# A change to a kernel

A Trainium2 kernel in raw Bass. Each change is traced through the code before it is run; then its result is given, and at the end why.

## The inputs

From the reference program:

~~~python
kernel_name = 'mk_gnn_ffn_d2_gnn_r32_11a4a8'
~~~

The reference program's inputs, by name, type and shape:

~~~text
x: float32 [256, 512]
src: int32 [8448]
dst: int32 [8448]
edge_type_4: int32 [8448]
edge_weight: float32 [8448]
L0_gnn_W: float32 [512, 512]
L0_gnn_b: float32 [512]
L0_gnn_diffusion_weights: float32 [4]
L0_ffn_ln1_g: float32 [512]
L0_ffn_ln1_b: float32 [512]
L0_ffn_Wq: float32 [512, 512]
L0_ffn_bq: float32 [512]
L0_ffn_Wk: float32 [512, 512]
L0_ffn_bk: float32 [512]
L0_ffn_Wv: float32 [512, 512]
L0_ffn_bv: float32 [512]
L0_ffn_Wo: float32 [512, 512]
L0_ffn_bo: float32 [512]
L0_ffn_gate_W: float32 [512, 8]
L0_ffn_gate_b: float32 [8]
L0_ffn_W1: float32 [8, 512, 2048]
L0_ffn_b1: float32 [8, 2048]
L0_ffn_W2: float32 [8, 2048, 512]
L0_ffn_b2: float32 [8, 512]
L1_gnn_W_self: float32 [512, 512]
L1_gnn_b_self: float32 [512]
L1_gnn_W_rel: float32 [4, 512, 512]
L1_gnn_b_rel: float32 [4, 512]
L1_gnn_ln1_g: float32 [512]
L1_gnn_ln1_b: float32 [512]
L1_gnn_ln2_g: float32 [512]
L1_gnn_ln2_b: float32 [512]
L1_gnn_W_ffn1: float32 [512, 1024]
L1_gnn_b_ffn1: float32 [1024]
L1_gnn_W_ffn2: float32 [1024, 512]
L1_gnn_b_ffn2: float32 [512]
L1_ffn_W: float32 [7, 160, 160]
L1_ffn_b: float32 [7, 160]
~~~

## The kernel

This version passes the check below. Parts that the changes do not touch are left out, as marked.

~~~python
from contextlib import ExitStack
import numpy as np
import concourse.bass as bass
from concourse import mybir
ALU = mybir.AluOpType
ACT = mybir.ActivationFunctionType
F32 = mybir.dt.float32
BF16 = mybir.dt.bfloat16
F16 = mybir.dt.float16
I32 = mybir.dt.int32
AX_X = mybir.AxisListType.X
ds = bass.ds
P = 128
N = 256
D = 512
NT = N // P
KD = D // P
H, HD = 8, 64
NE, FF = 8, 2048
NF = FF // P
R = 4
F2 = 2 * D
NF2 = F2 // P
EDGES = 8448
CH = EDGES // P
GC = 3
NG = 24
WD = 32
NW = N // WD
GE, GL = 160, 7
GA, GB = P, GE - P
OPCODE = 27
RESULT = 2
EPS = 1e-5
ROUND = 12582912.0
SLOT = 4096
V_BQ, V_BK, V_BF1, V_GA, V_GB = 0, 4, 8, 16, 22
NV = 28
RA_BV, RA_BO, RA_G, RA_B = range(4)
RB_G1, RB_B1, RB_G2, RB_B2, RB_BF2 = range(5)
M_GATE, M_DW, M_B6 = 0, 8, 12
NM = 16
def build(nc, a):
    with ExitStack() as ctx:
        def sb(name, shape, dt=F32):
            return ctx.enter_context(nc.sbuf_tensor(name, shape, dt))
        def sem(name):
            return ctx.enter_context(nc.semaphore(name))
        ps = ctx.enter_context(nc.psum_tensor("ps", [P, 8, 512], F32))
        ring = sb("ring", [P, 8, SLOT])
        pre = sb("pre", [P, 5 * KD * D])
# ... lines 52 to 54 left out
        rel = sb("rel", [P, NT, N * R])
        iota = sb("iota", [P, N * R], F16)
        ident = sb("ident", [P, P])
        ones = sb("ones", [P, P])
        tri = sb("tri", [P, P])
        rowsA = sb("rowsA", [P, 4, D])
        misc = sb("misc", [P, NM])
        vec = sb("vec", [P, NV])
        ebias = sb("ebias", [P, 2, NF + KD])
        Q0 = 32
# ... lines 65 to 67 left out
        rrow, rsum5 = srow[0:1, :], srow[Q0:Q0 + R + 1, :]
        edge_w = sb("edge_w", [P, NG * GC])
        srcf = sb("srcf", [P, NG * GC])
        dstf = sb("dstf", [P, CH])
        key = sb("key", [P, NG * GC])
        gatew = sb("gatew", [P, KD, NE])
        desc8 = sb("desc8", [P, NE])
# ... lines 75 to 80 left out
        sm = sb("sm", [P, 12, NT])
        g8 = sb("g8", [P, 6, NT, NE])
        cnt = sb("cnt", [1, 2 * NE], I32)
        nib = sb("nib", [P, NT, 4, 16])
        nibm = sb("nibm", [P, NT, 4])
        feat = sb("feat", [P, 2, NT, 3])
        m2 = sb("m2", [P, NT])
        res = sb("res", [P, 2, NT])
        oh16 = sb("oh16", [P, 4, 16])
        def view(base, at, shape, dt=None):
            n = int(np.prod(shape))
            v = base[:, at:at + n]
            if len(shape) == 2:
                v = v.rearrange("p (a b) -> p a b", a=shape[0])
            elif len(shape) == 3:
                v = v.rearrange("p (a b c) -> p a b c", a=shape[0], b=shape[1])
            return v
        KW = KD * D
# ... lines 99 to 102 left out
        B = view(s7, 0, (NT, N))
        S = view(s7, 512, (NT, N))
        A = view(s7, 1024, (NT, N))
        AT = view(s7, 1536, (NT, N))
        A2T = view(s7, 2048, (NT, N))
        PT = view(s7, 2560, (NT, N))
# ... lines 109 to 111 left out
        hidT = view(pre, 0, (NF, N))
        sortT = view(pre, NF * N, (KD, 2 * N))
        outsT = view(pre, NF * N + KD * 2 * N, (KD, 2 * N))
        free = NF * N + 2 * KD * 2 * N
        perm = view(pre, free, (NT, N))
        permT = view(pre, free + 512, (NT, N))
        relrhs = view(pre, free + 1024, (GC, WD * R))
        edge_i = s6[:, 0:3 * CH].bitcast(I32).rearrange("p (a c) -> p a c", a=3)
        srcoh = pre[:, 0:GC * N].rearrange("p (c n) -> p c n", c=GC)
        degt = view(pre, 1024, (1, N))[:, 0, :]
        mask5 = pre[Q0:Q0 + R, 2048:2048 + N * R].rearrange("p (d r) -> p d r", r=R)
        sorted_rows = view(pre, 0, (NT, D))
# ... lines 124 to 129 left out
        GWA = view(ring[:, 5, :], 0, (GL, GE))
        GWB = ring[0:GB, 5, GL * GE:2 * GL * GE].rearrange("p (l n) -> p l n", l=GL)
        GW0 = ring[0:3, 5, 2 * GL * GE:2 * GL * GE + GE]
        UT = view(pre, 0, (KD, R, N))
# ... lines 134 to 142 left out
        slot_in = [sem(f"slot{j}_in") for j in range(8)]
        slot_free = [sem(f"slot{j}_free") for j in range(8)]
        ebias_in = [sem(f"ebias{s}_in") for s in range(2)]
# ... lines 146 to 148 left out
        consts = sem("consts")
# ... lines 150 to 164 left out
        o_done, gate_done, gate_max, gate_exp, route_ready, cum_done, cnt_ready, perm_ready = map(
            sem, ("o_done", "gate_done", "gate_max", "gate_exp", "route_ready", "cum_done", "cnt_ready", "perm_ready"))
        sort_done, sort_ready, permt_done, permt_ready = map(sem, ("sort_done", "sort_ready", "permt_done", "permt_ready"))
        srcoh_built, relrhs_built, win_done, win_added = map(
            sem, ("srcoh_built", "relrhs_built", "win_done", "win_added"))
        deg_done, rel_ready = sem("deg_done"), sem("rel_ready")
        h_done, hid_ready, e2_done, outs_ready = map(sem, ("h_done", "hid_ready", "e2_done", "outs_ready"))
        outst_done, rows_ready, l0ffn_done = map(sem, ("outst_done", "rows_ready", "l0ffn_done"))
        u_done, ut_ready, h1_done = sem("u_done"), sem("ut_ready"), sem("h1_done")
# ... lines 174 to 177 left out
        gdve_ready = [sem(f"gdve{q}_ready") for q in range(2)]
        g_done = sem("g_done")
        out_ready = sem("out_ready")
        block = ctx.enter_context(nc.Block())
        @block.sync
        def _(sp):
            sp.dma_start(x[:], a["x"].rearrange("(t p) d -> p t d", p=P)).then_inc(x_in, 16)
            sp.dma_start(edge_i, a["edges"]).then_inc(edge_in, 16)
            sp.dma_start(edge_w[:, 0:CH], a["edge_w"]).then_inc(edge_in, 16)
            sp.dma_start(W0, a["W0"].rearrange("(k p) n -> p k n", p=P)).then_inc(w0_in, 16)
            for n, w in enumerate((Wq, Wk, Wv, Wo)):
                sp.dma_start(w, a["Wqkvo"][n].rearrange("(k p) n -> p k n", p=P)).then_inc(qkvo_in[n], 16)
            sp.dma_start(gatew[:], a["gate_W"].rearrange("(k p) n -> p k n", p=P)).then_inc(gate_in, 16)
            def load_slot(i, j):
                sp.dma_start(ring[:, j, :], a["experts"][ds(2 * i + j // 4, 1), j % 4].rearrange("a p n -> p (a n)"))\
                    .then_inc(slot_in[j], 16)
            def load_bias(i, s):
                sp.dma_start(ebias[:, s, :], a["expert_b"][ds(2 * i + s, 1)].rearrange("a p n -> p (a n)"))\
                    .then_inc(ebias_in[s], 16)
            for j in range(6):
                load_slot(0, j)
            load_bias(0, 0)
            load_bias(0, 1)
            sp.wait_ge(o_done, NT)
            for j in (6, 7):
                load_slot(0, j)
            with sp.Fori(1, NE // 2) as i:
                for s in range(2):
                    for j in range(4 * s, 4 * s + 3):
                        sp.wait_ge(slot_free[j], i)
                        load_slot(i, j)
                    sp.wait_ge(e2_done, 2 * i + s)
                    load_slot(i, 4 * s + 3)
                    sp.wait_ge(outs_ready, 2 * i + s)
                    load_bias(i, s)
            last = NE // 2
            for j in range(2):
                sp.wait_ge(slot_free[j], last)
            sp.dma_start(Wrel, a["W_rel"].rearrange("r (k p) n -> p r k n", p=P)).then_inc(wrel_in, 16)
            sp.wait_ge(slot_free[2], last)
            sp.dma_start(Wself, a["W_self"].rearrange("(k p) n -> p k n", p=P)).then_inc(wself_in, 16)
            sp.dma_start(rowsB, a["rowsB"][0:4, :].partition_broadcast(P)).then_inc(rowsb_in, 16)
            sp.wait_ge(e2_done, NE)
            sp.dma_start(Wf1, a["W_f1"].rearrange("(k p) n -> p k n", p=P)).then_inc(wf1_in, 16)
            sp.wait_ge(slot_free[4], last)
            sp.dma_start(Wf2, a["W_f2"].rearrange("(k p) n -> p k n", p=P)).then_inc(wf2_in, 16)
            sp.wait_ge(slot_free[5], last)
            sp.dma_start(GWA, a["GW"][0:GL, 0:GA, :].rearrange("l p n -> p l n")).then_inc(gw_in, 16)
            sp.dma_start(GWB, a["GW"][0:GL, GA:GE, :].rearrange("l p n -> p l n")).then_inc(gw_in, 16)
            sp.dma_start(GW0, a["GW0"]).then_inc(gw_in, 16)
            sp.dma_start(rowF2, a["rowsB"][4, :].partition_broadcast(P)).then_inc(rowsb_in, 16)
            sp.wait_ge(out_ready, 1)
            sp.dma_start(a["out"].rearrange("(t p) d -> p t d", p=P), outrow).then_inc(out_done, 16)
            sp.wait_ge(out_done, 16)
        @block.gpsimd
        def _(pool):
            steps = 0
            nc.gpsimd.iota(iota[:], [[1, N * R]], base=0, channel_multiplier=0,
                           allow_small_or_imprecise_dtypes=True).then_inc(consts, 1)
            nc.gpsimd.memset(srcf[:, CH:], 0.0).then_inc(consts, 1)
            nc.gpsimd.memset(key[:, CH:], float(R * (N - 1))).then_inc(consts, 1)
            nc.gpsimd.memset(edge_w[:, CH:], 0.0).then_inc(consts, 1)
            nc.gpsimd.memset(ones[:], 1.0).then_inc(consts, 1)
            nc.gpsimd.memset(nhalf[:], -0.5).then_inc(consts, 1)
            pool.wait_ge(consts, 6)
            nc.gpsimd.memset(rsum5, 1.0).then_inc(consts, 1)
            pool.wait_ge(consts, 7)
            nc.gpsimd.memset(ident[:], 0.0).then_inc(pool_step, 1)
            pool.wait_ge(pool_step, 1)
            nc.gpsimd.affine_select(out=ident[:], in_=ident[:], compare_op=ALU.not_equal, fill=1.0, base=0,
                                    pattern=[[-1, P]], channel_multiplier=1).then_inc(consts, 1)
            pool.wait_ge(consts, 8)
            nc.gpsimd.affine_select(out=tri[:], in_=ones[:], compare_op=ALU.is_gt, fill=0.0, base=0,
                                    pattern=[[1, P]], channel_multiplier=-1).then_inc(consts, 1)
            nc.gpsimd.iota(desc8[:], [[-1, NE]], base=NE, channel_multiplier=0,
                           allow_small_or_imprecise_dtypes=True).then_inc(consts, 1)
            nc.gpsimd.iota(desc16[:], [[0, 4], [-1, 16]], base=16, channel_multiplier=0,
                           allow_small_or_imprecise_dtypes=True).then_inc(consts, 1)
            for n in range(7):
                pool.wait_ge(ln_var, n + 1)
                nc.gpsimd.tensor_scalar(vpe[:], mv[:, :, 1], EPS, None, ALU.add).then_inc(pool_step, 1)
                pool.wait_ge(pool_step, n + 2)
                nc.gpsimd.tensor_tensor(rstd[:], vpe[:], nhalf[:], ALU.pow).then_inc(ln_rstd, 1)
        CONSTS = 11
        @block.scalar
        def _(act):
            act.dma_start(vec[:], a["vec"]).then_inc(small_in, 16)
            act.dma_start(b0row, a["b0"]).then_inc(small_in, 16)
            act.dma_start(biasR, a["biasR"]).then_inc(small_in, 16)
            act.dma_start(misc[:], a["misc"][0, :].partition_broadcast(P)).then_inc(rows_in, 16)
            act.dma_start(rowsA[:], a["rowsA"].partition_broadcast(P)).then_inc(rows_in, 16)
            act.wait_ge(small_in, 48)
            act.wait_ge(k_done, 1)
            for j in range(KD):
                ins = nc.scalar.activation(kT[:, j, :], ps[:, 4 + j // 2, (j % 2) * N:(j % 2 + 1) * N], ACT.Identity,
                                           bias=vec[:, V_BK + j:V_BK + j + 1])
            ins.then_inc(k_ready, 1)
            for h in range(H):
                act.wait_ge(neg_max, h + 1)
                if h >= 2:
                    act.wait_ge(probt_done, h - 1)
                for t in range(NT):
                    ins = nc.scalar.activation(prob[:, h % 2, t, :], ps[:, h % 2, t * N:(t + 1) * N], ACT.Exp,
                                               bias=sm[:, 2 * (h % 2), t:t + 1], accum_out=sm[:, 2 * (h % 2) + 1, t:t + 1])
                ins.then_inc(exp_done, 1)
            act.wait_ge(gate_max, 1)
            for t in range(NT):
                ins = nc.scalar.activation(g8[:, 1, t, :], g8[:, 0, t, :], ACT.Exp, bias=sm[:, 5, t:t + 1],
                                           accum_out=sm[:, 6, t:t + 1])
            ins.then_inc(gate_exp, 1)
            with act.Fori(0, NE // 2) as i:
                for s in range(2):
                    act.wait_ge(ebias_in[s], 16 * i + 16)
                    act.wait_ge(e2_done, 2 * i + s + 1)
                    for f in range(NF):
                        act.wait_ge(h_done, (2 * i + s) * NF + f + 1)
                        nc.scalar.activation(hidT[:, f, :], ps[:, f % 4, 0:N], ACT.Gelu_apprx_tanh,
                                             bias=ebias[:, s, f:f + 1]).then_inc(hid_ready, 1)
            for f in range(NF2):
                act.wait_ge(f1_done, f + 1)
                nc.scalar.activation(hT[:, f, :], ps[:, 4 + f % 4, 0:N], ACT.Gelu,
                                     bias=vec[:, V_BF1 + f:V_BF1 + f + 1]).then_inc(f1_ready, 1)
            for l in range(GL - 1):
                for q in range(2):
                    act.wait_ge(ga_done[q], l + 1)
                    nc.scalar.activation(ghA[:, l % 2, q, :], ps[:, 2 * q, 0:N], ACT.Relu,
                                         bias=vec[:, V_GA + l:V_GA + l + 1]).then_inc(gact_ready[q], 1)
        @block.tensor
        def _(pe):
            mm = nc.tensor.matmul
            def adj_chunk(c, s, **flags):
                pe.wait_ge(adj_built, c + 1)
                for t in range(NT):
                    ins = mm(ps[:, t, 0:N], onehot[:, s, 0, t * P:(t + 1) * P], onehot[:, s, 1, :], **flags)
                ins.then_inc(adj_used, 1)
            def transposes(bank, src, done):
                for k in range(KD):
                    for t in range(NT):
                        at = (k % 2) * N + t * P
                        ins = nc.tensor.transpose(ps[:, bank + k // 2, at:at + P], src[:, t, k * P:(k + 1) * P], ident[:])
                ins.then_inc(done, 1)
            adj_chunk(0, 0, start=True, stop=False)
            adj_chunk(1, 1, start=False, stop=False)
            with pe.Fori(1, CH // 2 - 1) as i:
                adj_chunk(2 * i, 0, start=False, stop=False)
                adj_chunk(2 * i + 1, 1, start=False, stop=False)
            adj_chunk(CH - 2, 0, start=False, stop=False)
            adj_chunk(CH - 1, 1, start=False, stop=True)
            pe.wait_ge(consts, CONSTS)
            pe.wait_ge(b_ready, 1)
            for t in range(NT):
                for u in range(NT):
# ... lines 330 to 374 left out
            ins.then_inc(v_done, 1)
            def scores(h):
                p0, j = HD * (h % 2), h // 2
                if h >= 2:
                    pe.wait_ge(exp_done, h - 1)
                for t in range(NT):
                    ins = mm(ps[:, h % 2, t * N:(t + 1) * N], qT[p0:p0 + HD, j, t * P:(t + 1) * P], kT[p0:p0 + HD, j, :],
                             start=True, stop=True)
                ins.then_inc(score_done, 1)
# ... lines 384 to 438 left out
            for t in range(NT):
                for u in range(NT):
                    ins = nc.tensor.transpose(ps[:, 6, u * N + t * P:u * N + (t + 1) * P], perm[:, t, u * P:(u + 1) * P], ident[:])
            ins.then_inc(permt_done, 1)
            with pe.Fori(0, NG) as g:
                with pe.Fori(0, NW) as w:
                    pe.wait_ge(srcoh_built, g + 1)
                    pe.wait_ge(relrhs_built, g * NW + w + 1)
                    for t in range(NT):
                        for c in range(GC):
                            ins = mm(ps[:, t, 0:WD * R], srcoh[:, c, t * P:(t + 1) * P], relrhs[:, c, :],
                                     start=c == 0, stop=c == GC - 1)
                    ins.then_inc(win_done, 1)
            pe.wait_ge(win_added, NG * NW)
            for c in range(2):
                for t in range(NT):
                    ins = mm(ps[:, c, :], ones[:], rel[:, t, c * 512:(c + 1) * 512], start=t == 0, stop=t == NT - 1)
                ins.then_inc((e2_done, deg_done)[c], 1)
            pe.wait_ge(rel_ready, 1)
            pe.wait_ge(sort_ready, 1)
            pe.wait_ge(permt_ready, 1)
            with pe.Fori(0, NE // 2) as i:
                for s in range(2):
                    e = 2 * i + s
                    off = pe.value_load(cnt[0:1, ds(e, 1)], min_val=0, max_val=N)
                    for f in range(NF):
                        half, fi = divmod(f, NF // 2)
                        q = 4 * s + half
                        if fi == 0:
                            pe.wait_ge(slot_in[q], 16 * i + 16)
                        if f >= 4:
                            pe.wait_ge(hid_ready, e * NF + f - 3)
                        w1 = ring[:, q, :].rearrange("p (k n) -> p k n", k=KD)
                        for k in range(KD):
                            ins = mm(ps[:, f % 4, 0:N], w1[:, k, fi * P:(fi + 1) * P], sortT[:, k, ds(off, N)],
                                     start=k == 0, stop=k == KD - 1)
                        ins.then_inc(h_done, 1)
                    pe.wait_ge(outs_ready, e + 1)
                    for f in range(NF):
                        half, fi = divmod(f, NF // 2)
                        q = 4 * s + 2 + half
                        if fi == 0:
                            pe.wait_ge(slot_in[q], 16 * i + 16)
                        pe.wait_ge(hid_ready, e * NF + f + 1)
                        w2 = ring[:, q, :].rearrange("p (f n) -> p f n", f=NF // 2)
                        for j in range(KD):
                            ins = mm(ps[:, 4 + j, 0:N], w2[:, fi, j * P:(j + 1) * P], hidT[:, f, :],
                                     start=f == 0, stop=f == NF - 1)
                        if f == 0:
                            ins.then_inc(slot_free[4 * s], 1)
                        if f == 1:
                            ins.then_inc(slot_free[4 * s + 1], 1)
                        if f == NF // 2 - 1:
                            ins.then_inc(slot_free[4 * s + 2], 1)
                        if f == NF - 1:
                            ins.then_inc(e2_done, 1)
            pe.wait_ge(outs_ready, NE + 1)
            for u in range(NT):
                for j in range(KD):
# ... lines 498 to 503 left out
                ins.then_inc(l0ffn_done, 1)
            pe.wait_ge(xn_ready, 4)
            transposes(0, xn, xt_done)
            for n in range(2 * KD):
                f, c = divmod(n, 2)
                if n >= 4:
                    pe.wait_ge(ut_ready, n - 3)
# ... lines 511 to 574 left out
        def _(dve):
            V = nc.vector
            steps = [0]
            def link(ins):
                steps[0] += 1
                ins.then_inc(dve_step, 1)
                dve.wait_ge(dve_step, steps[0])
            norms = [0]
            def normalise(src, done=None):
                norms[0] += 1
                for t in range(NT):
# ... lines 586 to 589 left out
                for t in range(NT):
# ... lines 591 to 593 left out
                    else:
                        link(ins)
            def affine(gain, shift, done=None):
                link(V.tensor_tensor(xn[:], xn[:], gain.unsqueeze(1).broadcast_to([P, NT, D]), ALU.mult))
                ins = V.tensor_tensor(xn[:], xn[:], shift.unsqueeze(1).broadcast_to([P, NT, D]), ALU.add)
                if done is not None:
                    ins.then_inc(done, 1)
                else:
                    link(ins)
            dve.wait_ge(edge_in, 32)
            link(V.tensor_copy(srcf[:, 0:CH], edge_i[:, 0, :]))
            link(V.tensor_copy(dstf[:], edge_i[:, 1, :]))
            link(V.tensor_copy(key[:, 0:CH], edge_i[:, 2, :]))
            link(V.scalar_tensor_tensor(key[:, 0:CH], dstf[:], float(R), key[:, 0:CH], ALU.mult, ALU.add))
            dve.wait_ge(consts, CONSTS)
            dve.wait_ge(x_in, 16)
            def adj_chunk(c, s):
                V.tensor_scalar(onehot[:, s, 0, :], iota[:, 0:N], srcf[:, ds(c, 1)], None, ALU.is_equal)
                V.tensor_scalar(onehot[:, s, 1, :], iota[:, 0:N], dstf[:, ds(c, 1)], None, ALU.is_equal).then_inc(adj_built, 1)
            adj_chunk(0, 0)
            adj_chunk(1, 1)
# ... lines 615 to 618 left out
            normalise(x, xn_ready)
            dve.wait_ge(adj_used, CH)
            V.tensor_scalar(B, ps[:, 0:2, 0:N], 1.0, None, ALU.min).then_inc(b_ready, 1)
            dve.wait_ge(b_ready, 1)
            dve.wait_ge(bt_done, 1)
# ... lines 624 to 647 left out
            V.scalar_tensor_tensor(PT, ps[:, 5, :].rearrange("p (t n) -> p t n", t=NT), misc[:, M_DW + 3:M_DW + 4], PT,
                                   ALU.mult, ALU.add).then_inc(pt_ready, 1)
            dve.wait_ge(gt_done, 1)
            V.tensor_copy(rrow, ps[0:1, 2, 0:N])
# ... lines 652 to 668 left out
            def row_max(h):
                dve.wait_ge(score_done, h + 1)
                link(V.tensor_reduce(sm[:, 4, :], ps[:, h % 2, :].rearrange("p (t n) -> p t n", t=NT), AX_X, ALU.max))
                V.tensor_scalar(sm[:, 2 * (h % 2), :], sm[:, 4, :], -1.0, None, ALU.mult).then_inc(neg_max, 1)
                dve.wait_ge(neg_max, h + 1)
# ... lines 674 to 700 left out
            link(V.tensor_reduce(sm[:, 4, :], g8[:, 0], AX_X, ALU.max))
            V.tensor_scalar(sm[:, 5, :], sm[:, 4, :], -1.0, None, ALU.mult).then_inc(gate_max, 1)
            dve.wait_ge(gate_exp, 1)
            link(V.reciprocal(sm[:, 10, :], sm[:, 6, :]))
# ... lines 705 to 715 left out
            dve.wait_ge(cum_done, 1)
            V.tensor_copy(cnt[:], ps[0:1, 5, NT * NE:(NT + 2) * NE]).then_inc(cnt_ready, 1)
            link(V.tensor_tensor(g8[:, 5], g8[:, 3], ps[:, 5, 0:NT * NE].rearrange("p (t e) -> p t e", t=NT), ALU.mult))
            link(V.tensor_reduce(sm[:, 9, :], g8[:, 5], AX_X, ALU.add))
# ... lines 720 to 723 left out
            dve.wait_ge(sort_done, 1)
            V.tensor_copy(sortT[:, :, 0:N], ps[:, 2:4, :].rearrange("p b (k n) -> p (b k) n", k=2)).then_inc(sort_ready, 1)
            dve.wait_ge(permt_done, 1)
            V.tensor_copy(permT, ps[:, 6, :].rearrange("p (u n) -> p u n", u=NT)).then_inc(permt_ready, 1)
            link(V.memset(rel[:], 0.0))
            with dve.Fori(0, NG) as g:
                for c in range(GC):
                    ins = V.tensor_scalar(srcoh[:, c, :], iota[:, 0:N], srcf[:, ds(g * GC + c, 1)], None, ALU.is_equal)
                ins.then_inc(srcoh_built, 1)
                with dve.Fori(0, NW) as w:
                    for c in range(GC):
                        ins = V.tensor_scalar(relrhs[:, c, :], iota[:, ds(w * (WD * R), WD * R)], key[:, ds(g * GC + c, 1)],
                                              edge_w[:, ds(g * GC + c, 1)], ALU.is_equal, ALU.mult)
                    ins.then_inc(relrhs_built, 1)
                    dve.wait_ge(win_done, g * NW + w + 1)
                    part = rel[:, :, ds(w * (WD * R), WD * R)]
                    V.tensor_tensor(part, ps[:, 0:2, 0:WD * R], part, ALU.add).then_inc(win_added, 1)
                    dve.wait_ge(win_added, g * NW + w + 1)
            dve.wait_ge(deg_done, 1)
            sums = ps[:, 0:2, :].rearrange("p c (d r) -> p (c d) r", r=R)
            link(V.tensor_reduce(degt, sums, AX_X, ALU.add))
            link(V.tensor_tensor(mask5, ps[Q0:Q0 + R, 0:2, :].rearrange("p c (d r) -> p (c d) r", r=R),
                                 ident[Q0:Q0 + R, Q0:Q0 + R].unsqueeze(1).broadcast_to([R, N, R]), ALU.mult))
            link(V.tensor_scalar(degt, degt, 1.0, None, ALU.max))
            link(V.reciprocal(degt, degt))
            link(V.tensor_reduce(rsum5[0:R, :], mask5, AX_X, ALU.add))
            link(V.tensor_tensor(rsum5[0:R, :], rsum5[0:R, :], degt[Q0:Q0 + R, :], ALU.mult))
            for t in range(NT):
                v = rel[:, t, :].rearrange("p (d r) -> p d r", r=R)
                ins = V.tensor_tensor(v, v, degt.unsqueeze(2).broadcast_to([P, N, R]), ALU.mult)
            ins.then_inc(rel_ready, 1)
            V.memset(outsT[:], 0.0).then_inc(outs_ready, 1)
            with dve.Fori(0, NE // 2) as i:
                for s in range(2):
                    e = 2 * i + s
                    off = dve.value_load(cnt[0:1, ds(e, 1)], min_val=0, max_val=N)
                    dve.wait_ge(ebias_in[s], 16 * i + 16)
                    dve.wait_ge(e2_done, e + 2)
                    dve.wait_ge(outs_ready, e + 1)
                    for j in range(KD):
                        ins = V.tensor_scalar(outsT[:, j, ds(off, N)], ps[:, 4 + j, 0:N], ebias[:, s, NF + j:NF + j + 1],
                                              None, ALU.add)
                    ins.then_inc(outs_ready, 1)
            dve.wait_ge(outst_done, 1)
            V.tensor_copy(sorted_rows, ps[:, 0:2, :]).then_inc(rows_ready, 1)
            for t in range(NT):
# ... lines 770 to 832 left out
def kernel(**inputs):
# ... lines 834 to 837 left out
    def pad_rows(m):
        return np.concatenate([m, np.zeros((P - m.shape[0], m.shape[1]), m.dtype)], 0)
    def columns(v):
        return v.reshape(-1, P).T
    gb = g["L1_ffn_b"]
    GW = g["L1_ffn_W"].transpose(0, 2, 1)
# ... lines 844 to 872 left out
    for name, v in arrays.items():
        v = c(v)
        sent[f"in_{name}"] = v
        aps[name] = nc.dram_tensor(f"in_{name}", v.shape, mybir.dt.from_np(v.dtype), kind="ExternalInput").ap()
    aps["out"] = nc.dram_tensor("out_0", (N, D), F32, kind="ExternalOutput").ap()
# ... lines 878 to 881 left out
~~~

## The check

Each version is built for the chip and then run in the instruction-level simulator with its race detector on. The run must end, and the outputs must be finite and agree with the reference within bounds. A version can fail by a data race, a semaphore race, a deadlock, NaN or inf, wrong values, a read of memory that it has not written, or a refusal by the build. The simulator fills memory that was never written with NaN and refuses most reads of bytes that still belong to an earlier tile.

## Change 1, to the kernel above

~~~diff
--- before.py
+++ after.py
@@ -27,6 +27,8 @@
 NG = 24
 WD = 32
 NW = N // WD
+GPE = NG // NE
+WIDTHS = (64, 128, 256)
 GE, GL = 160, 7
 GA, GB = P, GE - P
 OPCODE = 27
@@ -68,7 +70,9 @@
         rrow, rsum5 = srow[0:1, :], srow[Q0:Q0 + R + 1, :]
         edge_w = sb("edge_w", [P, NG * GC])
         srcf = sb("srcf", [P, NG * GC])
-        dstf = sb("dstf", [P, CH])
+        dstf = sb("dstf", [P, NG * GC])
+        span = sb("span", [NG * GC, 2])
+        winf = sb("winf", [1, 4, NG])
         key = sb("key", [P, NG * GC])
         gatew = sb("gatew", [P, KD, NE])
         desc8 = sb("desc8", [P, NE])
@@ -81,6 +85,7 @@
         sm = sb("sm", [P, 12, NT])
         g8 = sb("g8", [P, 6, NT, NE])
         cnt = sb("cnt", [1, 2 * NE], I32)
+        win = sb("win", [1, NG + 1], I32)
         nib = sb("nib", [P, NT, 4, 16])
         nibm = sb("nibm", [P, NT, 4])
         feat = sb("feat", [P, 2, NT, 3])
@@ -115,9 +120,10 @@
         free = NF * N + 2 * KD * 2 * N
         perm = view(pre, free, (NT, N))
         permT = view(pre, free + 512, (NT, N))
-        relrhs = view(pre, free + 1024, (GC, WD * R))
+        rowsAf = rowsA[:].rearrange("p a n -> p (a n)")
+        srcoh = [view(rowsAf, b * GC * N, (GC, N)) for b in range(2)]
+        relrhs = [view(rowsAf, 2 * GC * N, (GC, WD * R)), view(pre, free + 1024, (GC, WD * R))]
         edge_i = s6[:, 0:3 * CH].bitcast(I32).rearrange("p (a c) -> p a c", a=3)
-        srcoh = pre[:, 0:GC * N].rearrange("p (c n) -> p c n", c=GC)
         degt = view(pre, 1024, (1, N))[:, 0, :]
         mask5 = pre[Q0:Q0 + R, 2048:2048 + N * R].rearrange("p (d r) -> p d r", r=R)
         sorted_rows = view(pre, 0, (NT, D))
@@ -167,6 +173,9 @@
         sort_done, sort_ready, permt_done, permt_ready = map(sem, ("sort_done", "sort_ready", "permt_done", "permt_ready"))
         srcoh_built, relrhs_built, win_done, win_added = map(
             sem, ("srcoh_built", "relrhs_built", "win_done", "win_added"))
+        dstf_ready = sem("dstf_ready")
+        dstt_done, span_ready, spant_done, win_ready = map(sem, ("dstt_done", "span_ready", "spant_done", "win_ready"))
+        group_built, group_done, group_added = map(sem, ("group_built", "group_done", "group_added"))
         deg_done, rel_ready = sem("deg_done"), sem("rel_ready")
         h_done, hid_ready, e2_done, outs_ready = map(sem, ("h_done", "hid_ready", "e2_done", "outs_ready"))
         outst_done, rows_ready, l0ffn_done = map(sem, ("outst_done", "rows_ready", "l0ffn_done"))
@@ -178,6 +187,15 @@
         gdve_ready = [sem(f"gdve{q}_ready") for q in range(2)]
         g_done = sem("g_done")
         out_ready = sem("out_ready")
+        HB = 3
+        def by_width(eng, n, run):
+            with eng.If(n < WIDTHS[0] + 1):
+                run(WIDTHS[0])
+            with eng.Else():
+                with eng.If(n < WIDTHS[1] + 1):
+                    run(WIDTHS[1])
+                with eng.Else():
+                    run(WIDTHS[2])
         block = ctx.enter_context(nc.Block())
         @block.sync
         def _(sp):
@@ -236,17 +254,18 @@
                            allow_small_or_imprecise_dtypes=True).then_inc(consts, 1)
             nc.gpsimd.memset(srcf[:, CH:], 0.0).then_inc(consts, 1)
             nc.gpsimd.memset(key[:, CH:], float(R * (N - 1))).then_inc(consts, 1)
+            nc.gpsimd.memset(dstf[:, CH:], float(N - 1)).then_inc(consts, 1)
             nc.gpsimd.memset(edge_w[:, CH:], 0.0).then_inc(consts, 1)
             nc.gpsimd.memset(ones[:], 1.0).then_inc(consts, 1)
             nc.gpsimd.memset(nhalf[:], -0.5).then_inc(consts, 1)
-            pool.wait_ge(consts, 6)
+            pool.wait_ge(consts, 7)
             nc.gpsimd.memset(rsum5, 1.0).then_inc(consts, 1)
-            pool.wait_ge(consts, 7)
+            pool.wait_ge(consts, 8)
             nc.gpsimd.memset(ident[:], 0.0).then_inc(pool_step, 1)
             pool.wait_ge(pool_step, 1)
             nc.gpsimd.affine_select(out=ident[:], in_=ident[:], compare_op=ALU.not_equal, fill=1.0, base=0,
                                     pattern=[[-1, P]], channel_multiplier=1).then_inc(consts, 1)
-            pool.wait_ge(consts, 8)
+            pool.wait_ge(consts, 9)
             nc.gpsimd.affine_select(out=tri[:], in_=ones[:], compare_op=ALU.is_gt, fill=0.0, base=0,
                                     pattern=[[1, P]], channel_multiplier=-1).then_inc(consts, 1)
             nc.gpsimd.iota(desc8[:], [[-1, NE]], base=NE, channel_multiplier=0,
@@ -258,7 +277,7 @@
                 nc.gpsimd.tensor_scalar(vpe[:], mv[:, :, 1], EPS, None, ALU.add).then_inc(pool_step, 1)
                 pool.wait_ge(pool_step, n + 2)
                 nc.gpsimd.tensor_tensor(rstd[:], vpe[:], nhalf[:], ALU.pow).then_inc(ln_rstd, 1)
-        CONSTS = 11
+        CONSTS = 12
         @block.scalar
         def _(act):
             act.dma_start(vec[:], a["vec"]).then_inc(small_in, 16)
@@ -285,14 +304,19 @@
                 ins = nc.scalar.activation(g8[:, 1, t, :], g8[:, 0, t, :], ACT.Exp, bias=sm[:, 5, t:t + 1],
                                            accum_out=sm[:, 6, t:t + 1])
             ins.then_inc(gate_exp, 1)
+            act.wait_ge(cnt_ready, 1)
             with act.Fori(0, NE // 2) as i:
                 for s in range(2):
-                    act.wait_ge(ebias_in[s], 16 * i + 16)
-                    act.wait_ge(e2_done, 2 * i + s + 1)
-                    for f in range(NF):
-                        act.wait_ge(h_done, (2 * i + s) * NF + f + 1)
-                        nc.scalar.activation(hidT[:, f, :], ps[:, f % 4, 0:N], ACT.Gelu_apprx_tanh,
-                                             bias=ebias[:, s, f:f + 1]).then_inc(hid_ready, 1)
+                    e = 2 * i + s
+                    n = act.value_load(cnt[0:1, ds(NE + e, 1)], min_val=0, max_val=N)
+                    def gelus(w):
+                        act.wait_ge(ebias_in[s], 16 * i + 16)
+                        act.wait_ge(e2_done, e + 1)
+                        for f in range(NF):
+                            act.wait_ge(h_done, e * NF + f + 1)
+                            nc.scalar.activation(hidT[:, f, 0:w], ps[:, f % HB, 0:w], ACT.Gelu_apprx_tanh,
+                                                 bias=ebias[:, s, f:f + 1]).then_inc(hid_ready, 1)
+                    by_width(act, n, gelus)
             for f in range(NF2):
                 act.wait_ge(f1_done, f + 1)
                 nc.scalar.activation(hT[:, f, :], ps[:, 4 + f % 4, 0:N], ACT.Gelu,
@@ -316,6 +340,14 @@
                         at = (k % 2) * N + t * P
                         ins = nc.tensor.transpose(ps[:, bank + k // 2, at:at + P], src[:, t, k * P:(k + 1) * P], ident[:])
                 ins.then_inc(done, 1)
+            pe.wait_ge(consts, CONSTS)
+            pe.wait_ge(dstf_ready, 1)
+            nc.tensor.transpose(ps[0:NG * GC, 6, 0:P], dstf[:], ident[:]).then_inc(dstt_done, 1)
+            pe.wait_ge(span_ready, 1)
+            for m in range(2):
+                ins = nc.tensor.transpose(ps[0:1, 7, m * NG * GC:(m + 1) * NG * GC], span[:, m:m + 1],
+                                          ident[0:NG * GC, 0:NG * GC])
+            ins.then_inc(spant_done, 1)
             adj_chunk(0, 0, start=True, stop=False)
             adj_chunk(1, 1, start=False, stop=False)
             with pe.Fori(1, CH // 2 - 1) as i:
@@ -323,7 +355,6 @@
                 adj_chunk(2 * i + 1, 1, start=False, stop=False)
             adj_chunk(CH - 2, 0, start=False, stop=False)
             adj_chunk(CH - 1, 1, start=False, stop=True)
-            pe.wait_ge(consts, CONSTS)
             pe.wait_ge(b_ready, 1)
             for t in range(NT):
                 for u in range(NT):
@@ -439,59 +470,85 @@
             for t in range(NT):
                 for u in range(NT):
                     ins = nc.tensor.transpose(ps[:, 6, u * N + t * P:u * N + (t + 1) * P], perm[:, t, u * P:(u + 1) * P], ident[:])
-            ins.then_inc(permt_done, 1)
-            with pe.Fori(0, NG) as g:
-                with pe.Fori(0, NW) as w:
-                    pe.wait_ge(srcoh_built, g + 1)
-                    pe.wait_ge(relrhs_built, g * NW + w + 1)
-                    for t in range(NT):
-                        for c in range(GC):
-                            ins = mm(ps[:, t, 0:WD * R], srcoh[:, c, t * P:(t + 1) * P], relrhs[:, c, :],
-                                     start=c == 0, stop=c == GC - 1)
-                    ins.then_inc(win_done, 1)
-            pe.wait_ge(win_added, NG * NW)
-            for c in range(2):
-                for t in range(NT):
-                    ins = mm(ps[:, c, :], ones[:], rel[:, t, c * 512:(c + 1) * 512], start=t == 0, stop=t == NT - 1)
-                ins.then_inc((e2_done, deg_done)[c], 1)
-            pe.wait_ge(rel_ready, 1)
+                ins.then_inc((e2_done, permt_done)[t], 1)
             pe.wait_ge(sort_ready, 1)
             pe.wait_ge(permt_ready, 1)
+            pe.wait_ge(win_ready, 1)
+            pe.wait_ge(cnt_ready, 1)
+            wide = pe.value_load(win[0:1, NG:NG + 1], min_val=0, max_val=1)
+            with pe.If(wide > 0):
+                with pe.Fori(0, NG) as g:
+                    with pe.Fori(0, NW) as w:
+                        pe.wait_ge(srcoh_built, g + 1)
+                        pe.wait_ge(relrhs_built, g * NW + w + 1)
+                        for t in range(NT):
+                            for c in range(GC):
+                                ins = mm(ps[:, HB, t * WD * R:(t + 1) * WD * R], srcoh[0][:, c, t * P:(t + 1) * P],
+                                         relrhs[0][:, c, :], start=c == 0, stop=c == GC - 1)
+                        ins.then_inc(win_done, 1)
+                pe.wait_ge(win_added, NG * NW)
+            with pe.Else():
+                pe.wait_ge(group_added, 1)
+            def group(e, s, m):
+                n = e * GPE + m
+                b = (s * GPE + m) % 2
+                pe.wait_ge(group_built, n + 1)
+                pe.wait_ge(group_added, n + 1)
+                for t in range(NT):
+                    for c in range(GC):
+                        ins = mm(ps[:, HB, t * WD * R:(t + 1) * WD * R], srcoh[b][:, c, t * P:(t + 1) * P],
+                                 relrhs[b][:, c, :], start=c == 0, stop=c == GC - 1)
+                ins.then_inc(group_done, 1)
             with pe.Fori(0, NE // 2) as i:
                 for s in range(2):
                     e = 2 * i + s
                     off = pe.value_load(cnt[0:1, ds(e, 1)], min_val=0, max_val=N)
-                    for f in range(NF):
-                        half, fi = divmod(f, NF // 2)
-                        q = 4 * s + half
-                        if fi == 0:
-                            pe.wait_ge(slot_in[q], 16 * i + 16)
-                        if f >= 4:
-                            pe.wait_ge(hid_ready, e * NF + f - 3)
-                        w1 = ring[:, q, :].rearrange("p (k n) -> p k n", k=KD)
-                        for k in range(KD):
-                            ins = mm(ps[:, f % 4, 0:N], w1[:, k, fi * P:(fi + 1) * P], sortT[:, k, ds(off, N)],
-                                     start=k == 0, stop=k == KD - 1)
-                        ins.then_inc(h_done, 1)
+                    n = pe.value_load(cnt[0:1, ds(NE + e, 1)], min_val=0, max_val=N)
+                    def hidden(w):
+                        for f in range(NF):
+                            half, fi = divmod(f, NF // 2)
+                            q = 4 * s + half
+                            if fi == 0:
+                                pe.wait_ge(slot_in[q], 16 * i + 16)
+                            if f >= HB:
+                                pe.wait_ge(hid_ready, e * NF + f - HB + 1)
+                            w1 = ring[:, q, :].rearrange("p (k n) -> p k n", k=KD)
+                            for k in range(KD):
+                                ins = mm(ps[:, f % HB, 0:w], w1[:, k, fi * P:(fi + 1) * P], sortT[:, k, ds(off, w)],
+                                         start=k == 0, stop=k == KD - 1)
+                            ins.then_inc(h_done, 1)
+                    def output(w):
+                        for f in range(NF):
+                            half, fi = divmod(f, NF // 2)
+                            q = 4 * s + 2 + half
+                            if fi == 0:
+                                pe.wait_ge(slot_in[q], 16 * i + 16)
+                            pe.wait_ge(hid_ready, e * NF + f + 1)
+                            w2 = ring[:, q, :].rearrange("p (f n) -> p f n", f=NF // 2)
+                            for j in range(KD):
+                                ins = mm(ps[:, 4 + j, 0:w], w2[:, fi, j * P:(j + 1) * P], hidT[:, f, 0:w],
+                                         start=f == 0, stop=f == NF - 1)
+                            if f == 0:
+                                ins.then_inc(slot_free[4 * s], 1)
+                            if f == 1:
+                                ins.then_inc(slot_free[4 * s + 1], 1)
+                            if f == NF // 2 - 1:
+                                ins.then_inc(slot_free[4 * s + 2], 1)
+                            if f == NF - 1:
+                                ins.then_inc(e2_done, 1)
+                    by_width(pe, n, hidden)
+                    with pe.If(wide < 1):
+                        for m in range(GPE):
+                            group(e, s, m)
                     pe.wait_ge(outs_ready, e + 1)
-                    for f in range(NF):
-                        half, fi = divmod(f, NF // 2)
-                        q = 4 * s + 2 + half
-                        if fi == 0:
-                            pe.wait_ge(slot_in[q], 16 * i + 16)
-                        pe.wait_ge(hid_ready, e * NF + f + 1)
-                        w2 = ring[:, q, :].rearrange("p (f n) -> p f n", f=NF // 2)
-                        for j in range(KD):
-                            ins = mm(ps[:, 4 + j, 0:N], w2[:, fi, j * P:(j + 1) * P], hidT[:, f, :],
-                                     start=f == 0, stop=f == NF - 1)
-                        if f == 0:
-                            ins.then_inc(slot_free[4 * s], 1)
-                        if f == 1:
-                            ins.then_inc(slot_free[4 * s + 1], 1)
-                        if f == NF // 2 - 1:
-                            ins.then_inc(slot_free[4 * s + 2], 1)
-                        if f == NF - 1:
-                            ins.then_inc(e2_done, 1)
+                    by_width(pe, n, output)
+            with pe.If(wide < 1):
+                pe.wait_ge(group_added, NG + 1)
+            pe.wait_ge(outs_ready, NE)
+            for c in range(2):
+                for t in range(NT):
+                    ins = mm(ps[:, 4 + c, :], ones[:], rel[:, t, c * 512:(c + 1) * 512], start=t == 0, stop=t == NT - 1)
+            ins.then_inc(deg_done, 1)
             pe.wait_ge(outs_ready, NE + 1)
             for u in range(NT):
                 for j in range(KD):
@@ -504,6 +561,7 @@
                 ins.then_inc(l0ffn_done, 1)
             pe.wait_ge(xn_ready, 4)
             transposes(0, xn, xt_done)
+            pe.wait_ge(rel_ready, 1)
             for n in range(2 * KD):
                 f, c = divmod(n, 2)
                 if n >= 4:
@@ -602,11 +660,25 @@
                     link(ins)
             dve.wait_ge(edge_in, 32)
             link(V.tensor_copy(srcf[:, 0:CH], edge_i[:, 0, :]))
-            link(V.tensor_copy(dstf[:], edge_i[:, 1, :]))
+            V.tensor_copy(dstf[:, 0:CH], edge_i[:, 1, :]).then_inc(dstf_ready, 1)
+            dve.wait_ge(dstf_ready, 1)
             link(V.tensor_copy(key[:, 0:CH], edge_i[:, 2, :]))
-            link(V.scalar_tensor_tensor(key[:, 0:CH], dstf[:], float(R), key[:, 0:CH], ALU.mult, ALU.add))
+            link(V.scalar_tensor_tensor(key[:, 0:CH], dstf[:, 0:CH], float(R), key[:, 0:CH], ALU.mult, ALU.add))
             dve.wait_ge(consts, CONSTS)
             dve.wait_ge(x_in, 16)
+            dve.wait_ge(dstt_done, 1)
+            V.tensor_reduce(span[:, 0:1], ps[0:NG * GC, 6, 0:P], AX_X, ALU.min)
+            V.tensor_reduce(span[:, 1:2], ps[0:NG * GC, 6, 0:P], AX_X, ALU.max).then_inc(span_ready, 1)
+            dve.wait_ge(spant_done, 1)
+            ext = ps[0:1, 7, 0:2 * NG * GC].rearrange("p (m g c) -> p m g c", m=2, c=GC)
+            link(V.tensor_reduce(winf[:, 0, :], ext[:, 0], AX_X, ALU.min))
+            link(V.tensor_reduce(winf[:, 1, :], ext[:, 1], AX_X, ALU.max))
+            link(V.tensor_scalar(winf[:, 0, :], winf[:, 0, :], float(N - WD), None, ALU.min))
+            link(V.tensor_tensor(winf[:, 2, :], winf[:, 1, :], winf[:, 0, :], ALU.subtract))
+            link(V.tensor_reduce(winf[:, 3, 0:1], winf[:, 2, :], AX_X, ALU.max))
+            V.tensor_scalar(win[:, 0:NG], winf[:, 0, :], float(R), None, ALU.mult)
+            V.tensor_scalar(win[:, NG:], winf[:, 3, 0:1], float(WD), None, ALU.is_ge).then_inc(win_ready, 1)
+            dve.wait_ge(win_ready, 1)
             def adj_chunk(c, s):
                 V.tensor_scalar(onehot[:, s, 0, :], iota[:, 0:N], srcf[:, ds(c, 1)], None, ALU.is_equal)
                 V.tensor_scalar(onehot[:, s, 1, :], iota[:, 0:N], dstf[:, ds(c, 1)], None, ALU.is_equal).then_inc(adj_built, 1)
@@ -725,24 +797,68 @@
             V.tensor_copy(sortT[:, :, 0:N], ps[:, 2:4, :].rearrange("p b (k n) -> p (b k) n", k=2)).then_inc(sort_ready, 1)
             dve.wait_ge(permt_done, 1)
             V.tensor_copy(permT, ps[:, 6, :].rearrange("p (u n) -> p u n", u=NT)).then_inc(permt_ready, 1)
-            link(V.memset(rel[:], 0.0))
-            with dve.Fori(0, NG) as g:
+            V.memset(outsT[:], 0.0).then_inc(outs_ready, 1)
+            V.memset(rel[:], 0.0).then_inc(group_added, 1)
+            dve.wait_ge(group_added, 1)
+            wide = dve.value_load(win[0:1, NG:NG + 1], min_val=0, max_val=1)
+            def sources(b, first):
                 for c in range(GC):
-                    ins = V.tensor_scalar(srcoh[:, c, :], iota[:, 0:N], srcf[:, ds(g * GC + c, 1)], None, ALU.is_equal)
-                ins.then_inc(srcoh_built, 1)
-                with dve.Fori(0, NW) as w:
-                    for c in range(GC):
-                        ins = V.tensor_scalar(relrhs[:, c, :], iota[:, ds(w * (WD * R), WD * R)], key[:, ds(g * GC + c, 1)],
-                                              edge_w[:, ds(g * GC + c, 1)], ALU.is_equal, ALU.mult)
-                    ins.then_inc(relrhs_built, 1)
-                    dve.wait_ge(win_done, g * NW + w + 1)
-                    part = rel[:, :, ds(w * (WD * R), WD * R)]
-                    V.tensor_tensor(part, ps[:, 0:2, 0:WD * R], part, ALU.add).then_inc(win_added, 1)
-                    dve.wait_ge(win_added, g * NW + w + 1)
+                    ins = V.tensor_scalar(srcoh[b][:, c, :], iota[:, 0:N], srcf[:, ds(first + c, 1)], None, ALU.is_equal)
+                return ins
+            def weights(b, first, col):
+                for c in range(GC):
+                    ins = V.tensor_scalar(relrhs[b][:, c, :], iota[:, ds(col, WD * R)], key[:, ds(first + c, 1)],
+                                          edge_w[:, ds(first + c, 1)], ALU.is_equal, ALU.mult)
+                return ins
+            def add_window(col):
+                part = rel[:, :, ds(col, WD * R)]
+                return V.tensor_tensor(part, ps[:, HB, 0:NT * WD * R].rearrange("p (t n) -> p t n", t=NT), part, ALU.add)
+            with dve.If(wide > 0):
+                with dve.Fori(0, NG) as g:
+                    sources(0, g * GC).then_inc(srcoh_built, 1)
+                    with dve.Fori(0, NW) as w:
+                        weights(0, g * GC, w * (WD * R)).then_inc(relrhs_built, 1)
+                        dve.wait_ge(win_done, g * NW + w + 1)
+                        add_window(w * (WD * R)).then_inc(win_added, 1)
+                        dve.wait_ge(win_added, g * NW + w + 1)
+            with dve.Else():
+                dve.wait_ge(group_added, 1)
+            dve.wait_ge(cnt_ready, 1)
+            with dve.Fori(0, NE // 2) as i:
+                for s in range(2):
+                    e = 2 * i + s
+                    def build(m):
+                        n, b = e * GPE + m, (s * GPE + m) % 2
+                        col = dve.value_load(win[0:1, ds(n, 1)], min_val=0, max_val=(N - WD) * R)
+                        sources(b, n * GC)
+                        weights(b, n * GC, col).then_inc(group_built, 1)
+                    def add(m):
+                        n = e * GPE + m
+                        col = dve.value_load(win[0:1, ds(n, 1)], min_val=0, max_val=(N - WD) * R)
+                        dve.wait_ge(group_done, n + 1)
+                        dve.wait_ge(group_added, n + 1)
+                        add_window(col).then_inc(group_added, 1)
+                    with dve.If(wide < 1):
+                        build(0)
+                        for m in range(1, GPE):
+                            build(m)
+                            add(m - 1)
+                        add(GPE - 1)
+                    off = dve.value_load(cnt[0:1, ds(e, 1)], min_val=0, max_val=N)
+                    n = dve.value_load(cnt[0:1, ds(NE + e, 1)], min_val=0, max_val=N)
+                    def place(w):
+                        dve.wait_ge(ebias_in[s], 16 * i + 16)
+                        dve.wait_ge(e2_done, e + 2)
+                        dve.wait_ge(outs_ready, e + 1)
+                        for j in range(KD):
+                            ins = V.tensor_scalar(outsT[:, j, ds(off, w)], ps[:, 4 + j, 0:w],
+                                                  ebias[:, s, NF + j:NF + j + 1], None, ALU.add)
+                        ins.then_inc(outs_ready, 1)
+                    by_width(dve, n, place)
             dve.wait_ge(deg_done, 1)
-            sums = ps[:, 0:2, :].rearrange("p c (d r) -> p (c d) r", r=R)
+            sums = ps[:, 4:6, :].rearrange("p c (d r) -> p (c d) r", r=R)
             link(V.tensor_reduce(degt, sums, AX_X, ALU.add))
-            link(V.tensor_tensor(mask5, ps[Q0:Q0 + R, 0:2, :].rearrange("p c (d r) -> p (c d) r", r=R),
+            link(V.tensor_tensor(mask5, ps[Q0:Q0 + R, 4:6, :].rearrange("p c (d r) -> p (c d) r", r=R),
                                  ident[Q0:Q0 + R, Q0:Q0 + R].unsqueeze(1).broadcast_to([R, N, R]), ALU.mult))
             link(V.tensor_scalar(degt, degt, 1.0, None, ALU.max))
             link(V.reciprocal(degt, degt))
@@ -752,18 +868,6 @@
                 v = rel[:, t, :].rearrange("p (d r) -> p d r", r=R)
                 ins = V.tensor_tensor(v, v, degt.unsqueeze(2).broadcast_to([P, N, R]), ALU.mult)
             ins.then_inc(rel_ready, 1)
-            V.memset(outsT[:], 0.0).then_inc(outs_ready, 1)
-            with dve.Fori(0, NE // 2) as i:
-                for s in range(2):
-                    e = 2 * i + s
-                    off = dve.value_load(cnt[0:1, ds(e, 1)], min_val=0, max_val=N)
-                    dve.wait_ge(ebias_in[s], 16 * i + 16)
-                    dve.wait_ge(e2_done, e + 2)
-                    dve.wait_ge(outs_ready, e + 1)
-                    for j in range(KD):
-                        ins = V.tensor_scalar(outsT[:, j, ds(off, N)], ps[:, 4 + j, 0:N], ebias[:, s, NF + j:NF + j + 1],
-                                              None, ALU.add)
-                    ins.then_inc(outs_ready, 1)
             dve.wait_ge(outst_done, 1)
             V.tensor_copy(sorted_rows, ps[:, 0:2, :]).then_inc(rows_ready, 1)
             for t in range(NT):
~~~

### Trace

1. Hunks in order.
- Constants: GPE = 24//8 = 3, WIDTHS (64, 128, 256).
- `dstf` grows from 66 to 72 columns; new `span` [72,2], `winf` [1,4,24], `win` [1,25] int32.
- `srcoh` and `relrhs` become two buffers each, in `rowsA` and `pre`.
- New semaphores dstf_ready, dstt_done, span_ready, spant_done, win_ready, group_built/done/added; HB = 3; `by_width`.
- Pool: one more memset, waits shifted, CONSTS 12.
- Scalar: Gelu at width w, PSUM banks f % 3.
- Tensor: early transposes into banks 6 and 7; window work in bank 3; expert widths; the `deg` matmuls move after the experts, into banks 4 and 5; a `rel_ready` wait moves.
- Vector: window bases, window groups between experts, `place`, degree sums from banks 4:6.

2. Does the consts count still add up? iota 1, srcf 2, key 3, dstf 4, edge_w 5, ones 6, nhalf 7; wait 7; rsum5 8; wait 8; ident 9; wait 9; tri 10, desc8 11, desc16 12. CONSTS = 12 matches.

3. Early transposes. `dstf` columns 0:66 come from the vector copy (dstf_ready), 66:72 from Pool (consts 12), and PE waits for both. Output [72,128] in bank 6 suits an input [128,72]. `span` [72,1] gives [1,72] twice, in bank 7 columns 0:144. PE waits span_ready, which sits on the later of two in-order reduces. PE's next work, `adj_chunk(0, 0)`, waits adj_built, which the vector engine raises only after its bank 7 reads. Closed.

4. Do the windows cover every edge? Base = min(min dst, 224); wide = 1 when max − base ≥ 32. Otherwise dst − base ≤ 31, so 128 columns from 4·base hold every key. Groups 22 and 23 are padding: dst 255, base 224, edge_w 0. Loads are bounded by 224·4 = 896, and 896 + 128 = 1024 is the end of `rel`. `winf` steps are linked; `win` is finished at win_ready.

5. New addresses. In `rowsA` (2048 columns): srcoh[0] 0:768, srcoh[1] 768:1536, relrhs[0] 1536:1920. In `pre` (10240): hidT 0:4096, sortT to 6144, outsT to 8192, perm to 8704, permT to 9216, relrhs[1] 9216:9600. All fit. Whether `rowsA` is read after the windows begin lies in left-out lines, so it is not judged.

6. Window pipeline, narrow case. rel's memset makes group_added 1. Vector order for expert 0: build 0, build 1, add 0, build 2, add 1, add 2. PE group n waits group_built ≥ n+1 and group_added ≥ n+1. Buffers b for n = 0..5 are 0,1,0,1,0,1. Build 2 reuses buffer 0 after add 0 waited group_done 1. A middle trip, n = 12 (e = 4, m = 0): b = 0, and add 11 has already waited group_done 12. Last, n = 23: group_added reaches 25 = NG + 1, the count PE awaits. Bank 3 is written by group n only after add n−1 has finished reading it. The two t halves are consecutive closed groups, so `start` at t = 1 clears bits only after t = 0 is complete, which the Trainium skill's PSUM page permits. Closed.

7. Hidden layer with three banks. At f = 3 PE waits hid_ready ≥ 16e + 1, which is Gelu f = 0, the reader of bank 0. At f = 15 it waits 16e + 13, Gelu f = 12, also bank 0. At the next expert's start all 16 Gelus are done, because `output(w)` waited for 16e + 16. Closed.

8. Counter shift in e2_done. It is now raised first by the t = 0 half of the permutation transposes, so expert e leaves e2_done at e + 2. ACT's e + 1, SP's 2i + s and the vector engine's e + 2 stay consistent. Expert 0's output also has outs_ready ≥ 1 before banks 4:8, after permt_ready for bank 6. Cycle? PE hidden needs ACT; groups need vector builds, which precede `place`; `place` needs PE output. No loop.

9. Do narrow widths leave stale results? Expert e writes off : off + w with w ≥ n, and expert e + 1 overwrites the tail beyond its own offset. Columns w:N are not read by the same expert. The meaning of cnt's second half is set in left-out lines.

10. The moved `deg` matmuls. They write `ps[:, 4 + c, :]`, banks 4 and 5, behind `pe.wait_ge(outs_ready, NE)`. Who reads those banks before? `place` of each expert reads `ps[:, 4 + j, 0:w]`, banks 4 to 7. Values of outs_ready: the memset gives 1, expert 0's place 2, expert 6's place 8, expert 7's place 9. So NE = 8 is met once expert 6 has been placed. PE already waited for exactly 8 before expert 7's own output, `pe.wait_ge(outs_ready, e + 1)` with e = 7. The new wait therefore adds nothing.

11. Could another wait cover expert 7's place? `group_added` ≥ 25 is raised by `add(GPE - 1)`, which precedes `by_width(dve, n, place)` on the vector engine. In the wide case no such wait applies. `outs_ready ≥ NE + 1` stands only after the `deg` loop. The vector engine starts place 7 on e2_done ≥ 9, raised by the last output matmul; PE's very next matmuls are the `deg` ones with `start=t == 0` into bank 4. The write to banks 4 and 5 and the reads of them by place 7 are unordered, on the same bank and quadrants. The Trainium skill's PSUM page calls such a pair a collision that the hardware does not arbitrate, with wrong data for the reader.

12. After that: DVE reads banks 4:6 on deg_done, and PE next writes banks 0:2, which nobody is reading. `rel` scaling follows deg_done, and PE takes rel_ready before the UT matmuls. degt at pre 1024:1280 and mask5 land in hidT, dead by then, since deg_done follows the last output matmul on PE.

13. Weighing: the steps up to the expert loop hold on the printed lines. The certain fault is an unordered PE write against the last expert's vector read in banks 4 and 5, present on every schedule whichever width branch is taken. Wrong values for the last expert's outputs could follow, but the race detector should meet the conflict first. The forecast is a data race.

Verdict before the run: it fails with a data race (chance of passing: 4 in 100).

### Result

The version failed with a data race.

~~~text
PsumBankConflict: PSUM bank conflict (core 0): PE WRITE(ps) and the earlier DVE READ(ps) both use PSUM bank 4, partitions 0-31, and nothing orders them: the earlier instruction is DVE instruction #473 and engine PE is only synchronized with DVE instructions through #472.
Prior Instruction I-4171 : DVE TensorScalarPtr out=[dt.float32@pre_set:R[DVE_tmp_4169][[10240, 128], [1, 64]]] in=[dt.float32@ps_set+2048:[[4096, 128], [1, 64]], dt.float32@ebias_set+36:[[40, 128], [1, 1]]] op0=AluOpType.add reverse0=False op1=AluOpType.bypass reverse1=False apply_transpose=False is_tensor_scalar_addr=False is_scalar_tensor_tensor=False is_tensor_tensor_scan=False negate_second_output=False 
Current Instruction I-2852 :  PE Matmult wait:S[outs_ready]>=8 out=[dt.float32@ps_set+2048:[[4096, 128], [1, 512]]] in=[dt.float32@rel_set:[[2048, 128], [1, 512]], dt.float32@ones_set:[[128, 128], [1, 128]]] start_tensor_calc=True stop_tensor_calc=False tile_size=(128, 128) tile_position=(0, 0) 
~~~

## Trying a fix

Steps 10 and 11 found this fault: the PE Matmult I-2852, waiting only `outs_ready` >= 8, writes bank 4 while DVE #473, the last place's first read, is unordered with it. The wait must count expert 7's place, which raises `outs_ready` to NE + 1.

~~~diff
--- before.py
+++ after.py
@@ -545,5 +545,5 @@
             with pe.If(wide < 1):
                 pe.wait_ge(group_added, NG + 1)
-            pe.wait_ge(outs_ready, NE)
+            pe.wait_ge(outs_ready, NE + 1)
             for c in range(2):
                 for t in range(NT):
~~~

The memset and eight places make `outs_ready` 9 = NE + 1; its last increment follows all four reads of banks 4 to 7, so both `deg` banks are free. Place 7 needs only output matmuls already issued, so no cycle arises. The later wait for 9 becomes redundant. The remaining risk is a fault hidden behind this one, chiefly a later reader of `rowsA` or a bank in left-out lines; the printed lines show none, so a pass is likely. Chance of passing: 88 in 100.

The patched version passed the check.

The run confirms, in the simulator and with no chip run, that the raised wait orders the `deg` matmuls behind expert 7's `place`. It cures the fault; because `place` raises `outs_ready` once, after its four reads, the wait also covers its reads of banks 6 and 7. The forecast's "Place 7 needs only output matmuls already issued" is too narrow: `place` also waits on `ebias_in` and `outs_ready`; neither needs the `deg` matmuls.

## Why change 1 failed

The rule, from the Trainium skill's PSUM page: two engines may not use one bank and quadrant unordered. Before the change the degree matmuls used banks 0 and 1, and `pe.wait_ge(win_added, NG * NW)` put them behind the last vector read there.

A chip could be harmed too: a collision with wrong data for the reader if the accesses meet, or expert 7's sums overwritten before they are read (not run).

The trace in hindsight. Steps 10 and 11 decided it, and they hold. Recounted: CONSTS 12, the buffers in `pre` up to 9600, `group_added` 25, the Gelu wait 16e + 13 and `e2_done` 9 all agree. The patched version's pass settles, only for the simulator and the branches that the run took, the doubt in step 5 about later readers of `rowsA` and in step 9 about the second half of `cnt`. Step 12's claim on banks 0:2 rested partly on left-out lines. Step 9 says too much of expert e + 1: after a 256-wide expert, a 64-wide one need not reach the end of the tail, and the columns past it are left to later experts.

To carry over. When matmuls are moved behind a loop into PSUM banks that the loop's last trip drains, count the semaphore with its initial increment: the wait must need an increment ordered after the last read, not a value that the last trip already waited for.
